# A change to a kernel

A Trainium2 kernel in Tile for eight cores. Each change is traced through the code before it is run; then its result is given, and at the end why.

## The inputs

From the reference program:

~~~python
kernel_name = 'mk_conv_preact_d2_conv_nchw512_e6a6fe'
~~~

The reference program's inputs, by name, type and shape, before any split over the cores:

~~~text
x: bfloat16 [16, 512, 64, 64]
L0_conv_K_w: bfloat16 [49, 512]
L0_conv_K_b: bfloat16 [49]
L0_conv_conv0_w: bfloat16 [512, 512]
L0_conv_conv0_b: bfloat16 [512]
L0_conv_ln_w: bfloat16 [512, 7, 7]
L0_conv_ln_b: bfloat16 [512, 7, 7]
L0_conv_conv1_w: bfloat16 [512, 512]
L0_conv_conv1_b: bfloat16 [512]
L1_conv_WA: bfloat16 [128, 512]
L1_conv_bA: bfloat16 [128]
L1_conv_WB: bfloat16 [128, 512]
L1_conv_bB: bfloat16 [128]
L1_conv_WV: bfloat16 [128, 512]
L1_conv_bV: bfloat16 [128]
L1_conv_WR: bfloat16 [512, 128]
L1_conv_bR: bfloat16 [512]
~~~

## The kernel

This version passes the check below.

~~~python
import numpy as np
from concourse import bass, mybir
from concourse.replica_groups import get_cc_xor_peer_info
F32 = mybir.dt.float32
BF = mybir.dt.bfloat16
ALU = mybir.AluOpType
ACTF = mybir.ActivationFunctionType
AX = mybir.AxisListType
N_CORES = 8
NB = 2
CB = 4
HW = 4096
KK = 49
def input_shard_spec():
    return {"x": (("core_a", "core_b", "hbm"), None, None, None)}
def bc(ap, *shape):
    return ap.to_broadcast(list(shape))
def kernel(tc, ins, outs):
    nc = tc.nc
    out = outs[0].rearrange("b (k p) h w -> b k p (h w)", p=128)
    xin = ins["x"].rearrange("b (k p) h w -> b k p (h w)", p=128)
    eye_np = np.eye(128, dtype=np.float32)
    grp_np = np.kron(np.eye(8), np.ones((16, 16))).astype(np.float32) / 16.0
    m8_np = np.tile(np.eye(8, dtype=np.float32), (16, 1))
    eye_d = nc.inline_tensor(eye_np, name="eyec")
    grp_d = nc.inline_tensor(grp_np, name="grpc")
    m8_d = nc.inline_tensor(m8_np, name="m8c")
    from contextlib import ExitStack
    with ExitStack() as es:
        cst = es.enter_context(tc.sbuf_pool(name="cst", bufs=1))
        big = es.enter_context(tc.sbuf_pool(name="big", bufs=1))
        wrk = es.enter_context(tc.sbuf_pool(name="wrk", bufs=2))
        ps = es.enter_context(tc.psum_pool(name="ps", bufs=1))
        dram = es.enter_context(tc.tile_pool(name="dram", bufs=1, space=bass.MemoryType.DRAM))
        es.enter_context(nc.allow_non_contiguous_dma(reason="small weight loads"))
        ND = 5
        land0 = dram.tile([7, ND, 128, HW // 2], BF, name="land0")
        land1 = [dram.tile([7, 128, HW // 2], BF, name=f"land1{i}") for i in range(3)]
        groups = [list(range(8))]
        def collective(shared, n):
            return tc.collective(replica_groups=groups, shared_outs=shared, sems=n, alternate_barrier_sems=True)
        held = ExitStack()
        es.enter_context(held)
        cc_now = [held.enter_context(collective([land0[:]], ND))]
        def ptile(shape, dt, tag, bufs):
            return ps.tile(shape, dt, name=tag, tag=tag, bufs=bufs)
        eye = cst.tile([128, 128], BF, name="eye")
        eyef = cst.tile([128, 128], F32, name="eyef")
        grp = cst.tile([128, 128], F32, name="grp")
        m8 = cst.tile([128, 8], F32, name="m8")
        grpn = cst.tile([128, 128], F32, name="grpn")
        junk = cst.tile([128, 1024], BF, name="junk")
        zero = cst.tile([128, 1], BF, name="zero")
        nc.vector.memset(zero[:], 0.0)
        onesf = cst.tile([128, 128], F32, name="onesf")
        onesb = cst.tile([128, 128], BF, name="onesb")
        allf = cst.tile([128, 128], F32, name="allf")
        xs_t = [big.tile([128, CB, HW], BF, name=f"x{b}") for b in range(NB)]
        kw_nt = wrk.tile([KK, 512], BF, name="kw_nt", tag="xT", bufs=2)
        nc.sync.dma_start(out=eyef[:], in_=eye_d[:, :])
        nc.sync.dma_start(out=xs_t[0][:, 3, :], in_=xin[0, 3])
        nc.sync.dma_start(out=xs_t[0][:, 0, :], in_=xin[0, 0])
        nc.sync.dma_start(out=grp[:], in_=grp_d[:, :])
        nc.sync.dma_start(out=kw_nt[:], in_=ins["L0_conv_K_w"][:, :])
        nc.sync.dma_start(out=xs_t[0][:, 1, :], in_=xin[0, 1])
        nc.sync.dma_start(out=xs_t[0][:, 2, :], in_=xin[0, 2])
        st_a = big.tile([128, HW], BF, name="st_a", tag="cvn", bufs=2)
        st_b = big.tile([128, 8 * 7 * 64], BF, name="st_b", tag="D", bufs=2)
        kw_n = kw_nt[:]
        w_n = [st_a[:, 2048 * i:2048 * (i + 1)].rearrange("p (o c) -> p o c", c=512) for i in range(2)]
        wabv_n = st_b[:, 512:2048].rearrange("p (i c) -> p i c", c=512)
        wr_n = st_b[:, 2048:2560].rearrange("p (o c) -> p o c", c=128)
        nc.sync.dma_start(out=m8[:], in_=m8_d[:, :])
        for i, wn in enumerate(("L0_conv_conv0_w", "L0_conv_conv1_w")):
            nc.sync.dma_start(out=w_n[i], in_=ins[wn].rearrange("(o p) c -> p o c", p=128))
        def colvec(name):
            t = cst.tile([128, 4], BF, name=name + "_b")
            nc.sync.dma_start(out=t[:], in_=ins[name][:].rearrange("(k p) -> p k", p=128))
            f = cst.tile([128, 4], F32, name=name + "_f")
            nc.vector.tensor_copy(f[:], t[:])
            return f
        b0 = colvec("L0_conv_conv0_b")
        b1 = colvec("L0_conv_conv1_b")
        bR = colvec("L1_conv_bR")
        lnw = cst.tile([128, 4, KK], BF, name="lnw")
        lnb = cst.tile([128, 4, KK], BF, name="lnb")
        nc.sync.dma_start(out=lnw[:], in_=ins["L0_conv_ln_w"].rearrange("(k p) i j -> p k (i j)", p=128))
        nc.sync.dma_start(out=lnb[:], in_=ins["L0_conv_ln_b"].rearrange("(k p) i j -> p k (i j)", p=128))
        babv = cst.tile([1, 384], BF, name="babv")
        for i, n in enumerate(("L1_conv_bA", "L1_conv_bB", "L1_conv_bV")):
            nc.sync.dma_start(out=babv[:, i * 128:(i + 1) * 128], in_=ins[n][:].rearrange("(a m) -> a m", a=1))
        for i, wn in enumerate(("L1_conv_WA", "L1_conv_WB", "L1_conv_WV")):
            nc.sync.dma_start(out=wabv_n[:, i], in_=ins[wn][:, :])
        nc.sync.dma_start(out=wr_n, in_=ins["L1_conv_WR"].rearrange("(o p) c -> p o c", p=128))
        for k in range(CB):
            nc.sync.dma_start(out=xs_t[1][:, k, :], in_=xin[1, k])
        nc.vector.tensor_scalar(grpn[:], grp[:], 1.0 / HW, None, ALU.mult)
        nc.vector.tensor_copy(eye[:], eyef[:])
        nc.vector.memset(onesf[:], 1.0)
        epst = cst.tile([128, 1], F32, name="epst")
        nc.vector.memset(epst[:], 1e-5)
        nc.vector.memset(onesb[:], 1.0)
        nc.vector.memset(allf[:], 1.0 / 128.0)
        def transposed(nat, rows, cols, dst_slice):
            nblk = (cols + 127) // 128
            t = ptile([128, 4, 128], BF, "tp", 2)
            for j in range(nblk):
                nc.tensor.transpose(t[:, j, :rows], nat[:, j * 128:(j + 1) * 128], eye[:rows, :rows])
            nc.scalar.copy(dst_slice, t[:, :nblk, :rows])
        kwT = cst.tile([128, 4, KK], BF, name="kwT")
        w0T = cst.tile([128, 4, 512], BF, name="w0T")
        w1T = cst.tile([128, 4, 512], BF, name="w1T")
        wabvT = cst.tile([128, 4, 384], BF, name="wabvT")
        wrT = cst.tile([128, 512], BF, name="wrT")
        ET = mybir.EngineType
        es.enter_context(tc.manual_schedule(engines={ET.PE, ET.Activation, ET.DVE, ET.SP, ET.Pool}))
        transposed(kw_n, KK, 512, kwT[:])
        def conv_weights():
            for i, dst in enumerate((w0T, w1T)):
                for o in range(4):
                    transposed(w_n[i][:, o], 128, 512, dst[:, :, o * 128:(o + 1) * 128])
        def late_weights():
            for i in range(3):
                transposed(wabv_n[:, i], 128, 512, wabvT[:, :, i * 128:(i + 1) * 128])
            for o in range(4):
                transposed(wr_n[:, o], 128, 128, wrT[:, o * 128:(o + 1) * 128].rearrange("p (a f) -> p a f", a=1))
        def stats_mm(t2, n, gmat):
            pst = ptile([128, 2, n], F32, "tp", 2)
            nc.tensor.matmul(pst[:].rearrange("p a n -> p (a n)"), gmat, t2.rearrange("p a n -> p (a n)"), start=True, stop=True)
            return pst
        def stats_fin(pst, n, m_out, r_out, tagp):
            nc.vector.tensor_copy(m_out, pst[:, 0])
            var = wrk.tile([128, n], F32, name=tagp + "var")
            nc.vector.tensor_tensor(var[:], m_out, m_out, ALU.mult)
            nc.vector.tensor_tensor(var[:], pst[:, 1], var[:], ALU.subtract)
            nc.vector.tensor_scalar(var[:], var[:], 0.0, 1e-5, ALU.max, ALU.add)
            I32 = mybir.dt.int32
            y = wrk.tile([128, n], F32, name=tagp + "y")
            w = wrk.tile([128, n], F32, name=tagp + "w")
            nc.vector.tensor_scalar(y[:].bitcast(I32), var[:].bitcast(I32), 1, None, ALU.arith_shift_right)
            nc.vector.tensor_scalar(y[:].bitcast(I32), y[:].bitcast(I32), -1, 0x5F3759DF, ALU.mult, ALU.add)
            nc.vector.tensor_scalar(var[:], var[:], -0.5, None, ALU.mult)
            for it in range(4):
                nc.vector.tensor_tensor(w[:], y[:], y[:], ALU.mult)
                nc.vector.tensor_tensor(w[:], w[:], var[:], ALU.mult)
                nc.vector.scalar_tensor_tensor(r_out if it == 3 else y[:], w[:], 1.5, y[:], ALU.add, ALU.mult)
        def moments(t2, j, mv):
            nc.vector.tensor_copy(t2[:, 0, j:j + 1], mv[:, 0:1])
            nc.vector.scalar_tensor_tensor(t2[:, 1, j:j + 1], mv[:, 0:1], mv[:, 0:1], mv[:, 1:2], ALU.mult, ALU.add)
        zrow = cst.tile([1, 98], BF, name="zrow")
        nc.vector.memset(zrow[:], 0.0)
        PW = 68
        NR = 9
        PL = NR * PW
        RUN = 8 * PW + 4
        def load(S, k):
            x, m4 = S["x"], S["m4"]
            xp = big.tile([128, 8, NR, PW], BF, name="xp", tag="xp", bufs=2)
            xr = x[:, k, :].rearrange("p (j e w) -> p e j w", e=8, w=64)
            nc.vector.tensor_copy(xp[:, 3:8, 0:8, 4:], xr[:, 0:5])
            nc.vector.tensor_copy(xp[:, 0:3, 1:9, 4:], xr[:, 5:8])
            mk = m4[:, k:k + 1]
            for dst in (xp[:, :, :, 0:4], xp[:, 0:3, 0, 4:], xp[:, 3:8, 8, 4:]):
                zb = bc(zero[:].rearrange("p (a b) -> p a b", a=1) if len(dst.shape) == 3
                        else zero[:].rearrange("p (a b c) -> p a b c", a=1, b=1), *dst.shape)
                nc.vector.tensor_scalar(dst, zb, mk, None, ALU.add)
            xpf = xp[:].rearrange("p a r w -> p (a r w)")
            xs = big.tile([128, 16 * RUN + 8], BF, name="xs", tag="xs", bufs=2)
            def parts(s0, s1):
                for s in range(s0, s1):
                    o0 = (s % 8) * PL + (s // 8) * PW
                    nc.sync.dma_start(out=xs[8 * s:8 * s + 8, :16 * RUN], in_=xpf[:, o0:o0 + RUN])
            return xs, parts
        def taps(S, k, hh):
            GS = S["GS"]
            D = big.tile([128, 8 * 7, 8, 8], BF, name="D", tag="D", bufs=2)
            src = GS[:112, (k * 16 + hh * 8) * 98:(k * 16 + hh * 8 + 8) * 98].rearrange("p (a t) -> p a t", t=14)[:, :, 0:8]
            for c in range(8):
                nc.vector.tensor_scalar(D[:112, :, c, :], src, m8[:112, c:c + 1], None, ALU.mult)
            return D
        def gn1(b, S):
            x = xs_t[b]
            S["t2"] = t2 = wrk.tile([128, 2, CB], F32, name="s1t2")
            if b == 0:
                sa = wrk.tile([128, 2, 4], F32, name="s1sa", bufs=1)
                for i in range(4):
                    for t in range(2):
                        nc.scalar.activation(junk[:], x[:, 3, i * 1024:(i + 1) * 1024], (ACTF.Copy, ACTF.Square)[t],
                                             accum_out=sa[:, t, i:i + 1])
            for k in range(3 if b == 0 else CB):
                st = wrk.tile([128, 8, 6], F32, name="s1st")
                for j in range(8):
                    nc.vector.bn_stats(st[:, j, :], x[:, k, j * 512:(j + 1) * 512])
                    yield
                mv = wrk.tile([128, 2], F32, name="s1mv")
                nc.vector.bn_aggr(mv[:], st[:].rearrange("p a b -> p (a b)"))
                moments(t2, k, mv)
            if b == 0:
                nc.vector.tensor_reduce(t2[:, :, 3], sa[:], AX.X, ALU.add)
                nc.vector.tensor_scalar(t2[:, :, 3], t2[:, :, 3], 1.0 / HW, None, ALU.mult)
        def fill(g, n):
            for _ in range(n):
                next(g, None)
        def front(b, S, more=None):
            x = xs_t[b]
            S["x"] = x
            t2 = S["t2"]
            S["m4"] = m4 = wrk.tile([128, CB], F32, name="m4")
            r4 = wrk.tile([128, CB], F32, name="r4")
            kws = wrk.tile([128, CB, KK], BF, name="kws", bufs=1)
            gt = dram.tile([8 * 64 * 98 + 98], BF, name="gtaps", bufs=2)
            nc.sync.dma_start(out=gt[8 * 64 * 98:].rearrange("(p f) -> p f", p=1), in_=zrow[:])
            G = wrk.tile([128, CB, 7, 14], BF, name="G", bufs=1)
            nc.vector.memset(G[:, :, :, 0:7], 0.0)
            xTs = {}
            def trans(jj):
                tp = ptile([128, 2, 512], BF, "tp", 2)
                for j in range(2):
                    n0 = (jj * 2 + j) * 128
                    for k in range(CB):
                        nc.tensor.transpose(tp[:, j, k * 128:(k + 1) * 128], x[:, k, n0:n0 + 128], eye[:])
                if b == 0:
                    if jj % 8 == 0:
                        xTs["h"] = big.tile([128, 8, 2, 512], BF, name="xTw", tag="xs", bufs=2)
                    xT = xTs["h"][:, jj % 8]
                else:
                    xT = wrk.tile([128, 2, 512], BF, name="xT", tag="xT", bufs=2)[:]
                nc.scalar.copy(xT, tp[:])
                return xT
            if b == 0:
                xT_l = [trans(jj) for jj in range(4)]
            pst = stats_mm(t2[:], CB, grp[:])
            yield 0.5
            stats_fin(pst, CB, m4[:], r4[:], "s1")
            for k in range(CB):
                nc.vector.tensor_scalar(kws[:, k, :], kwT[:, k, :], r4[:, k:k + 1], None, ALU.mult)
            yield 1
            if b == 0:
                xT_l += [trans(jj) for jj in range(4, 8)]
                fill(more, 6)
            L = big.tile([128, 32, KK], F32, name="L", tag="xp", bufs=2)
            for jj in range(4):
                pk = ptile([128, 8, KK], F32, "lg", 3)
                for j in range(8):
                    n0 = (jj * 8 + j) * 128
                    for k in range(CB):
                        nc.tensor.matmul(pk[:, j, :], x[:, k, n0:n0 + 128], kws[:, k, :], start=k == 0, stop=k == 3)
                nc.scalar.copy(L[:, jj * 8:(jj + 1) * 8, :], pk[:])
                yield 0.75
            if b == 0:
                xT_l += [trans(jj) for jj in range(8, 10)]
            m1 = wrk.tile([128, KK], F32, name="m1", bufs=1)
            nc.vector.tensor_reduce(m1[:], L[:].rearrange("p j k -> p k j"), AX.X, ALU.max)
            yield 1.5
            if b == 0:
                xT_l += [trans(jj) for jj in range(10, 14)]
            pm = ptile([KK, 128], F32, "lg", 3)
            nc.tensor.transpose(pm[:], m1[:], eyef[:])
            m49 = wrk.tile([KK, 1], F32, name="m49")
            nc.vector.tensor_reduce(m49[:], pm[:], AX.X, ALU.max)
            dm = wrk.tile([KK, KK], F32, name="dm", bufs=1)
            nc.vector.tensor_scalar(dm[:], eyef[:KK, :KK], m49[:], None, ALU.mult)
            yield 1
            pb = ptile([128, KK], F32, "lg", 3)
            nc.tensor.matmul(pb[:], onesf[:KK, :], dm[:], start=True, stop=True)
            if b == 0:
                xT_l += [trans(jj) for jj in range(14, 16)]
            mb = wrk.tile([128, KK], F32, name="mb", bufs=1)
            nc.vector.tensor_copy(mb[:], pb[:])
            nc.vector.tensor_tensor(L[:], L[:], bc(mb[:].rearrange("p (a k) -> p a k", a=1), 128, 32, KK), ALU.subtract)
            P = wrk.tile([128, 32, KK], BF, name="P", bufs=1)
            nc.scalar.activation(P[:], L[:], ACTF.Exp)
            yield 1.5
            if b == 0:
                conv_weights()
                fill(more, 14)
            else:
                yield None
            tagn = ("lg", 3) if b == 0 else ("cv", 2)
            acc = ptile([128, 5, KK], F32, *(("acc", 1) if b == 0 else tagn))
            xT_n = None if b == 0 else trans(0)
            for jj in range(16):
                xT = xT_l[jj] if b == 0 else xT_n
                if b == 1 and jj < 15:
                    xT_n = trans(jj + 1)
                for j in range(2):
                    jt = jj * 2 + j
                    for k in range(CB):
                        nc.tensor.matmul(acc[:, k, :], xT[:, j, k * 128:(k + 1) * 128], P[:, jt, :],
                                         start=jt == 0 and k == 0, stop=jt == 31, skip_group_check=True)
                    nc.tensor.matmul(acc[:, 4, :], onesb[:], P[:, jt, :], start=False, stop=jt == 31,
                                     skip_group_check=True)
                yield 0.5
            rs = wrk.tile([128, KK], F32, name="rs", bufs=1)
            nc.vector.reciprocal(rs[:], acc[:, 4, :])
            fm = wrk.tile([128, CB, KK], F32, name="fm", bufs=1)
            nc.vector.tensor_tensor(fm[:], acc[:, :4, :], bc(rs[:].rearrange("p (a k) -> p a k", a=1), 128, CB, KK), ALU.mult)
            f = wrk.tile([128, CB, KK], BF, name="f", bufs=1)
            for k in range(CB):
                nc.vector.tensor_scalar(f[:, k, :], fm[:, k, :], m4[:, k:k + 1], r4[:, k:k + 1], ALU.subtract, ALU.mult)
            S["xs0"], parts = load(S, 0)
            parts(0, 14)
            yield 2
            ph = ptile([128, CB, KK], F32, *tagn)
            for o in range(CB):
                for k in range(CB):
                    nc.tensor.matmul(ph[:, o, :], w0T[:, k, o * 128:(o + 1) * 128], f[:, k, :], start=k == 0, stop=k == 3)
            h = wrk.tile([128, CB, KK], F32, name="h", bufs=1)
            nc.vector.tensor_tensor(h[:], ph[:], bc(b0[:].rearrange("p (k a) -> p k a", a=1), 128, CB, KK), ALU.add)
            st = wrk.tile([128, 6], F32, name="lst")
            nc.vector.bn_stats(st[:], h[:].rearrange("p a b -> p (a b)"))
            mv = wrk.tile([128, 2], F32, name="lmv")
            nc.vector.bn_aggr(mv[:], st[:])
            t2 = wrk.tile([128, 2, 1], F32, name="lt2")
            moments(t2, 0, mv)
            yield 2
            g = wrk.tile([128, 1], F32, name="lgm")
            r = wrk.tile([128, 1], F32, name="lgr")
            pst = stats_mm(t2[:], 1, allf[:])
            stats_fin(pst, 1, g[:], r[:], "l")
            nc.vector.tensor_scalar(h[:], h[:], g[:, 0:1], r[:], ALU.subtract, ALU.mult)
            nc.vector.tensor_tensor(h[:], h[:], lnw[:], ALU.mult)
            nc.vector.tensor_tensor(h[:], h[:], lnb[:], ALU.add)
            hr = wrk.tile([128, CB, KK], BF, name="hr", bufs=1)
            nc.vector.tensor_scalar(hr[:], h[:], 0.0, None, ALU.max)
            yield 2.5
            pg = ptile([128, CB, KK], F32, *tagn)
            for o in range(CB):
                for k in range(CB):
                    nc.tensor.matmul(pg[:, o, :], w1T[:, k, o * 128:(o + 1) * 128], hr[:, k, :], start=k == 0, stop=k == 3)
            gf = wrk.tile([128, CB, KK], F32, name="gf", bufs=1)
            nc.vector.tensor_tensor(gf[:], pg[:], bc(b1[:].rearrange("p (k a) -> p k a", a=1), 128, CB, KK), ALU.add)
            for dy in range(7):
                nc.vector.tensor_tensor(G[:, :, :, 13 - dy], gf[:, :, 7 * dy:7 * dy + 7],
                                        bc(r4[:].rearrange("p (k a) -> p k a", a=1), 128, CB, 7), ALU.mult)
            gtv = gt[:8 * 64 * 98].rearrange("(c k g t) -> c k g t", c=8, k=CB, g=16)
            for k in range(CB):
                nc.sync.dma_start(out=gtv[:, k], in_=G[:, k].rearrange("p w t -> p (w t)"))
            S["cy"] = cy = wrk.tile([128, CB], F32, name="cy")
            nc.vector.tensor_reduce(cy[:], G[:].rearrange("p k a w -> p k (a w)"), AX.X, ALU.add)
            nc.vector.scalar_tensor_tensor(cy[:], cy[:], -1.0, m4[:], ALU.mult, ALU.mult)
            if b == 0:
                fill(more, 40)
            yield 2
            S["GS"] = GS = big.tile([128, 64 * 98], BF, name="GS")
            for s in range(14):
                o0 = 13 - s
                (nc.gpsimd if b == 0 and s % 2 else nc.sync).dma_start(
                    out=GS[8 * s:8 * s + 8, :], in_=gt[o0:o0 + 8 * 64 * 98].rearrange("(c f) -> c f", c=8))
            if b == 0:
                late_weights()
            yield 1
        def gn2(S, k0, k1):
            n = k1 - k0
            if k0 == 0:
                S["ws"] = wrk.tile([128, CB, 384], BF, name="ws", bufs=1)
                S["nm"] = wrk.tile([128, CB], BF, name="nm")
            ws, nm = S["ws"], S["nm"]
            t2 = wrk.tile([128, 2, n], F32, name=f"s2t2{n}")
            nc.vector.tensor_reduce(t2[:, 0], S["ysum"][:, k0:k1], AX.X, ALU.add)
            nc.vector.tensor_reduce(t2[:, 1], S["yss"][:, k0:k1], AX.X, ALU.add)
            m = wrk.tile([128, n], F32, name=f"s2m{n}")
            r = wrk.tile([128, n], F32, name=f"s2r{n}")
            pst = stats_mm(t2[:], n, grpn[:])
            stats_fin(pst, n, m[:], r[:], f"s2{n}")
            for k in range(k0, k1):
                nc.vector.tensor_scalar(ws[:, k, :], wabvT[:, k, :], r[:, k - k0:k - k0 + 1], None, ALU.mult)
            nc.vector.tensor_scalar(nm[:, k0:k1], m[:], -1.0, None, ALU.mult)
        def finish_steps(S, k, cvn):
            x, cy, ysum, yss = S["x"], S["cy"], S["ysum"], S["yss"]
            xv = x[:, k, :].rearrange("p (r u w) -> p u r w", u=8, w=64)
            cv = cvn[:].rearrange("p (u r w) -> p u r w", u=8, w=64)
            def square(i):
                for u in (2 * i, 2 * i + 1):
                    nc.scalar.activation(junk[:, :512].rearrange("p (r w) -> p r w", w=64), xv[:, u], ACTF.Square, accum_out=yss[:, k, u:u + 1])
            for i in range(4):
                for u in (2 * i, 2 * i + 1):
                    nc.vector.scalar_tensor_tensor(xv[:, u], cv[:, u], cy[:, k:k + 1], xv[:, u], ALU.add, ALU.add,
                                                   accum_out=ysum[:, k, u:u + 1])
                if i:
                    square(i - 1)
                yield
            square(3)
            if k == 2:
                gn2(S, 0, 3)
        def conv(SS):
            items = [(S, k) for S in SS for k in range(CB)]
            xs_n = SS[0]["xs0"]
            Dn = taps(SS[0], 0, 0)
            fin = iter(())
            yield
            for it, (S, k) in enumerate(items):
                nxt = items[it + 1] if it + 1 < len(items) else None
                xs = xs_n
                cvn = big.tile([128, HW], BF, name="cvn", tag="cvn", bufs=2)
                for G2 in range(8):
                    if G2 % 4 == 0:
                        D = Dn
                    if G2 == 0:
                        Dn = taps(S, k, 1)
                    if G2 == 1 and nxt:
                        xs_n, parts = load(*nxt)
                    if G2 >= 2 and k > 0:
                        next(fin, None)
                    elif G2 in (2, 3):
                        fill(fin, 2 if G2 == 2 else 3)
                    if G2 == 6 and nxt:
                        Dn2 = taps(*nxt, 0)
                    pc = ptile([128, 512], F32, "cv", 2)
                    for w in range(7):
                        for t in range(2):
                            g = 2 * G2 + t
                            st = g * RUN + w + 1
                            nc.tensor.matmul(
                                pc[64 * t:64 * t + 64, :],
                                D[:112, (g % 8) * 7 + w].rearrange("p c u -> p (c u)"),
                                xs[:112, st:st + 8 * PW].rearrange("p (r w) -> p r w", w=PW)[:, :, :64],
                                start=w == 0, stop=w == 6, tile_position=(0, 64 * t), skip_group_check=True)
                    stg = wrk.tile([128, 512], BF, name="stg", bufs=3)
                    nc.scalar.copy(stg[:], pc[:])
                    if 1 <= G2 <= 3 and nxt:
                        parts(5 * G2 - 5, min(5 * G2, 14))
                    for t in range(2):
                        g = 2 * G2 + t
                        (nc.gpsimd if S is SS0 else nc.sync).dma_start(out=cvn[g:128:16, :], in_=stg[64 * t:64 * t + 64, :])
                    if G2 == 7 and nxt:
                        Dn = Dn2
                    yield
                fin = finish_steps(S, k, cvn)
            SS[0]["conv_done"] = True
            for _ in fin:
                yield
        brow = cst.tile([128, 384], BF, name="brow")
        nc.vector.memset(brow[:], 0.0)
        def back(b, S):
            y, ws, nm = S["x"], S["ws"], S["nm"]
            pqs = {}
            def logits(step, k0, k1):
                if k0 == 0:
                    tag, n = ("cv", 2) if b == 1 and step % 5 >= 3 else ("lg", 3)
                    pqs[step] = ptile([128, 3, 128], F32, tag, n)
                pqf = pqs[step][:].rearrange("p a b -> p (a b)")
                for k in range(k0, k1):
                    nc.tensor.matmul(pqf, y[:, k, step * 128:(step + 1) * 128], ws[:, k, :], start=k == 0, stop=False)
            ahead = 5 if b == 1 else 3
            for step in range(ahead):
                logits(step, 0, 3)
            yield 0
            gn2(S, 3, 4)
            yield 1
            def bias_row():
                pbr = ptile([1, 384], F32, "tp", 2)
                for k in range(CB):
                    nc.tensor.matmul(pbr[:], nm[:, k:k + 1], ws[:, k, :], start=k == 0, stop=k == 3)
                nc.vector.tensor_tensor(brow[0:1, :], pbr[:], babv[:], ALU.add)
            yield 0.5
            V = big.tile([128, HW], BF, name="V", tag="xp", bufs=2)
            pgd = ptile([128, 128], F32, "acc", 1)
            st = {}
            vns = {}
            for step in range(35):
                if step < 32:
                    logits(step, 3 if step < ahead else 0, 4)
                    pq = pqs.pop(step)
                    pqf = pq[:].rearrange("p a b -> p (a b)")
                    if step == 0:
                        bias_row()
                    nc.tensor.matmul(pqf, onesb[:], brow[:], start=False, stop=True)
                    nmx = wrk.tile([128, 2], F32, name="nmx", bufs=4)
                    nc.vector.tensor_reduce(nmx[:], pq[:, 1:3, :], AX.X, ALU.max, negate=True)
                    eb = wrk.tile([128, 2, 128], BF, name="eb", bufs=3)
                    sm = wrk.tile([128, 2], F32, name="sm", bufs=4)
                    for t in range(2):
                        nc.scalar.activation(eb[:, t, :], pq[:, 1 + t, :], ACTF.Exp, bias=nmx[:, t:t + 1],
                                             accum_out=sm[:, t:t + 1])
                    st[step] = (pq, eb, sm)
                if 1 <= step <= 32:
                    pq, eb, sm = st[step - 1]
                    j = step - 1
                    if j % 4 == 0:
                        vns[j // 4] = wrk.tile([128, 4, 128], BF, name="vn")
                    rsm = wrk.tile([128, 2], F32, name="rsm", bufs=4)
                    nc.vector.reciprocal(rsm[:], sm[:])
                    a = wrk.tile([128, 128], BF, name="a", bufs=4)
                    if j % 2:
                        nc.scalar.activation(a[:], pq[:, 0, :], ACTF.Copy, scale=rsm[:, 0:1])
                    else:
                        nc.vector.tensor_scalar(a[:], pq[:, 0, :], rsm[:, 0:1], None, ALU.mult)
                    nc.vector.tensor_scalar(vns[j // 4][:, j % 4, :], eb[:, 1, :], rsm[:, 1:2], None, ALU.mult)
                    st[j] = (a, eb)
                if step >= 3:
                    j = step - 3
                    a, eb = st.pop(j)
                    nc.tensor.matmul(pgd[:], a[:], eb[:, 0, :], start=j == 0, stop=j == 31)
                    if j % 4 == 3:
                        tv = ptile([128, 4, 128], BF, "tp", 2)
                        vn = vns.pop(j // 4)
                        for i in range(4):
                            nc.tensor.transpose(tv[:, i, :], vn[:, i, :], eye[:])
                        nc.scalar.copy(V[:, (j // 4) * 512:(j // 4 + 1) * 512], tv[:].rearrange("p a b -> p (a b)"))
                yield 0.12
            gd = wrk.tile([128, 128], BF, name="gd", bufs=1)
            nc.vector.tensor_copy(gd[:], pgd[:])
            pm = ptile([128, 512], F32, "lg", 3)
            nc.tensor.matmul(pm[:], gd[:], wrT[:], start=True, stop=True)
            m2T = wrk.tile([128, 512], BF, name="m2T", bufs=1)
            nc.vector.tensor_copy(m2T[:], pm[:])
            for k in range(CB):
                for j in range(8):
                    tag, n = ("cv", 2) if b == 1 and j % 5 >= 3 else ("lg", 3)
                    po = ptile([128, 512], F32, tag, n)
                    sl = y[:, k, j * 512:(j + 1) * 512]
                    on_act = j % 2 == 1
                    nc.tensor.matmul(po[:], m2T[:, k * 128:(k + 1) * 128], V[:, j * 512:(j + 1) * 512], start=True, stop=not on_act)
                    if on_act:
                        nc.tensor.matmul(po[:], eye[:], sl, start=False, stop=True)
                        nc.scalar.activation(sl, po[:], ACTF.Identity, bias=bR[:, k:k + 1])
                    else:
                        nc.vector.scalar_tensor_tensor(sl, po[:], bR[:, k:k + 1], sl, ALU.add, ALU.add)
                    if b == 1 and k == 0 and j < 4:
                        ship_quarter(j, y)
                    elif j % 4 == 3:
                        ship(b, k, j // 4, y)
                    yield 0.12
        H2 = HW // 2
        CUTS = ((0, 48), (48, 96), (96, 128))
        def piece(i):
            return i // 2, slice((i % 2) * H2, (i % 2 + 1) * H2)
        def increments(arm):
            return sum(bin(get_cc_xor_peer_info(arm.logical + q, q).peer_dma_mask).count("1") for q in range(1, 8))
        def collect(b, i, place, senders=range(1, 8)):
            k, cols = piece(i)
            for q in senders:
                for lo, hi in CUTS:
                    nc.gpsimd.dma_start(out=out[2 * q + b, k][lo:hi, cols], in_=place(q)[lo:hi])
        def send(arm, cc, slot, dst, src):
            pi = get_cc_xor_peer_info(arm.logical, arm.logical % 8)
            cc.remote_dma(dst, src, remote_sem=slot, pid=pi.peer_pid,
                          routing_id=pi.peer_routing_id, dma_engine_mask=pi.peer_dma_mask)
        def in_dram(i):
            return lambda r: land0[r - 1, i]
        def in_x0(r):
            return xs_t[0][:, (r - 1) // 2, ((r - 1) % 2) * H2:((r - 1) % 2 + 1) * H2]
        def arms():
            return tc.SwitchCoreId([mybir.EngineType.Pool], n=128)
        def own(b, i, y):
            k, cols = piece(i)
            nc.gpsimd.dma_start(out=out[b, k][:, cols], in_=y[:, k, cols])
        def ship(b, k, h, y):
            i = 2 * k + h
            cols = piece(i)[1]
            cc = cc_now[0]
            if b == 0:
                place, slot, fresh = in_dram(i), cc.sems[min(i, ND - 1)], i == 0
            else:
                place, slot, fresh = place1[i], cc.sems[i % 4], i == 4
            for arm in arms():
                r = arm.logical % 8
                if r == 0:
                    if b == 0:
                        own(0, i, y)
                    if fresh:
                        cc.wait_entry_barrier(synchronizes=[])
                    if b == 1 or i < ND:
                        cc.wait_inc(slot, increments(arm), acquire=[place(q) for q in range(1, 8)])
                    if b == 1 and i != 3:
                        collect(b, i, place)
                elif b == 1 or i < ND:
                    send(arm, cc, slot, place(r), y[:, k, cols])
            if b == 1 and i == 3:
                held.close()
                cc_now[0] = held.enter_context(collective(shared1, 4))
                for arm in arms():
                    if arm.logical % 8 == 0:
                        collect(1, 3, place1[3])
                        for o in range(4):
                            own(1, o, y)
            if b == 1 and i == 7:
                for arm in arms():
                    if arm.logical % 8 == 0:
                        for o in range(4, 8):
                            own(1, o, y)
        def ship_quarter(s, y):
            cc = cc_now[0]
            cols = slice(512 * s, 512 * (s + 1))
            slot = cc.sems[s and s + 3]
            for arm in arms():
                r = arm.logical % 8
                if r == 0:
                    cc.wait_inc(slot, increments(arm), acquire=[place1[0](q)[:, cols] for q in range(1, 8)])
                    for q in every:
                        nc.gpsimd.dma_start(out=out[2 * q + 1, 0][:, cols], in_=place1[0](q)[:, cols])
                else:
                    send(arm, cc, slot, place1[0](r)[:, cols], y[:, 0, cols])
        def tile_round(cc, i, y):
            k, cols = piece(i)
            for arm in arms():
                r = arm.logical % 8
                if r == 0:
                    cc.wait_entry_barrier(synchronizes=[])
                    cc.wait_inc(cc.sems[-1], increments(arm), acquire=[in_x0(q) for q in range(1, 8)])
                    collect(0, i, in_x0)
                else:
                    send(arm, cc, cc.sems[-1], in_x0(r), y[:, k, cols])
        def on_rank0(*jobs):
            for arm in arms():
                if arm.logical % 8 == 0:
                    for i, senders in jobs:
                        collect(0, i, in_dram(i), senders)
        every = range(1, 8)
        def rest0(y):
            on_rank0((0, every), (1, every))
            held.close()
            for i in (5, 6):
                with collective([y[:]], 1) as cc:
                    on_rank0((i - 3, every))
                    tile_round(cc, i, y)
            on_rank0((4, range(1, 4)))
        def drain(g):
            for _ in g:
                pass
        def weave(main, aux, rate=1.0):
            due = 0.0
            for n in main:
                if n is None:
                    return
                due += n * rate
                while due >= 1.0:
                    next(aux, None)
                    due -= 1.0
        SS = [{}, {}]
        SS0 = SS[0]
        for b in range(NB):
            SS[b]["ysum"] = wrk.tile([128, CB, 8], F32, name="ysum")
            SS[b]["yss"] = wrk.tile([128, CB, 8], F32, name="yss")
        drain(gn1(0, SS[0]))
        g1 = gn1(1, SS[1])
        next(g1)
        drain(front(0, SS[0], g1))
        cs = conv(SS[:1])
        next(cs)
        f1 = front(1, SS[1])
        weave(f1, cs)
        while "conv_done" not in SS[0]:
            next(cs)
        fill(f1, 4)
        for _ in cs:
            fill(f1, 1)
        bk0 = back(0, SS[0])
        for n in (1, 1, 1):
            next(bk0)
            fill(f1, n)
        weave(f1, bk0, 2.5)
        cs = conv(SS[1:])
        next(cs)
        weave(bk0, cs, 1.5)
        rest0(xs_t[0])
        drain(cs)
        xa = [big.tile([128, 4, H2], BF, name=f"la{i}", tag="xs", bufs=2) for i in range(2)]
        ca = [big.tile([128, 2, H2], BF, name=f"lc{i}", tag="cvn", bufs=2) for i in range(2)]
        ga = big.tile([128, 3, H2], BF, name="lg_s", tag="GS")
        def in_xa(r):
            return xa[(r - 1) // 4][:, (r - 1) % 4]
        def in_ca(r):
            return ca[(r - 1) // 2][:, (r - 1) % 2] if r < 5 else ga[:, r - 5]
        def in_land(i):
            return lambda r: land1[i][r - 1]
        place1 = [in_xa, in_ca, in_land(0), in_land(1), in_x0, in_xa, in_land(2), in_ca]
        shared = [xs_t[0][:]] + [t[:] for t in xa + ca + [ga]]
        shared1 = shared + [land1[2][:]]
        cc_now[0] = held.enter_context(collective(shared + [land1[0][:], land1[1][:]], 8))
        on_rank0((4, range(4, 8)))
        tile_round(cc_now[0], 7, xs_t[0])
        drain(back(1, SS[1]))
        held.close()
~~~

## The check

Each version is built for the chip and then run in the instruction-level simulator with its race detector on. The run must end, and the outputs must be finite and agree with the reference within bounds. A version can fail by a data race, a semaphore race, a deadlock, NaN or inf, wrong values, a read of memory that it has not written, or a refusal by the build. The simulator fills memory that was never written with NaN and refuses most reads of bytes that still belong to an earlier tile. Tile gives a tile its slot at its first write; tiles of one tag take their slots in the order in which the code first writes them, while other ready work may be reordered; a deadlock over slots is found when the kernel is built.

## Change 1, to the kernel above

~~~diff
--- before.py
+++ after.py
@@ -35,7 +35,6 @@
         es.enter_context(nc.allow_non_contiguous_dma(reason="small weight loads"))
         ND = 5
         land0 = dram.tile([7, ND, 128, HW // 2], BF, name="land0")
-        land1 = [dram.tile([7, 128, HW // 2], BF, name=f"land1{i}") for i in range(3)]
         groups = [list(range(8))]
         def collective(shared, n):
             return tc.collective(replica_groups=groups, shared_outs=shared, sems=n, alternate_barrier_sems=True)
@@ -517,9 +516,7 @@
                         nc.scalar.activation(sl, po[:], ACTF.Identity, bias=bR[:, k:k + 1])
                     else:
                         nc.vector.scalar_tensor_tensor(sl, po[:], bR[:, k:k + 1], sl, ALU.add, ALU.add)
-                    if b == 1 and k == 0 and j < 4:
-                        ship_quarter(j, y)
-                    elif j % 4 == 3:
+                    if j % 4 == 3:
                         ship(b, k, j // 4, y)
                     yield 0.12
         H2 = HW // 2
@@ -548,60 +545,53 @@
             nc.gpsimd.dma_start(out=out[b, k][:, cols], in_=y[:, k, cols])
         def ship(b, k, h, y):
             i = 2 * k + h
-            cols = piece(i)[1]
+            (ship0, ship1)[b](i, y, y[:, k, piece(i)[1]])
+        def ship0(i, y, src):
             cc = cc_now[0]
-            if b == 0:
-                place, slot, fresh = in_dram(i), cc.sems[min(i, ND - 1)], i == 0
-            else:
-                place, slot, fresh = place1[i], cc.sems[i % 4], i == 4
             for arm in arms():
                 r = arm.logical % 8
                 if r == 0:
-                    if b == 0:
-                        own(0, i, y)
-                    if fresh:
+                    own(0, i, y)
+                    if i == 0:
                         cc.wait_entry_barrier(synchronizes=[])
-                    if b == 1 or i < ND:
-                        cc.wait_inc(slot, increments(arm), acquire=[place(q) for q in range(1, 8)])
-                    if b == 1 and i != 3:
-                        collect(b, i, place)
-                elif b == 1 or i < ND:
-                    send(arm, cc, slot, place(r), y[:, k, cols])
-            if b == 1 and i == 3:
-                held.close()
-                cc_now[0] = held.enter_context(collective(shared1, 4))
-                for arm in arms():
-                    if arm.logical % 8 == 0:
-                        collect(1, 3, place1[3])
-                        for o in range(4):
-                            own(1, o, y)
-            if b == 1 and i == 7:
-                for arm in arms():
-                    if arm.logical % 8 == 0:
-                        for o in range(4, 8):
-                            own(1, o, y)
-        def ship_quarter(s, y):
+                    if i < ND:
+                        cc.wait_inc(cc.sems[i], increments(arm), acquire=[in_dram(i)(q) for q in range(1, 8)])
+                elif i < ND:
+                    send(arm, cc, cc.sems[i], in_dram(i)(r), src)
+        def open_again(arm, cc, i):
+            for q in range(1, 8):
+                pi = get_cc_xor_peer_info(arm.logical, q)
+                cc.remote_sem_update(cc.sems[8 + i % 3], pid=pi.peer_pid, routing_id=pi.peer_routing_id,
+                                     dma_engine_mask=pi.peer_dma_mask & -pi.peer_dma_mask, release=[place1[i](q)])
+        def ship1(i, y, src):
             cc = cc_now[0]
-            cols = slice(512 * s, 512 * (s + 1))
-            slot = cc.sems[s and s + 3]
             for arm in arms():
                 r = arm.logical % 8
                 if r == 0:
-                    cc.wait_inc(slot, increments(arm), acquire=[place1[0](q)[:, cols] for q in range(1, 8)])
-                    for q in every:
-                        nc.gpsimd.dma_start(out=out[2 * q + 1, 0][:, cols], in_=place1[0](q)[:, cols])
+                    if i == 0:
+                        open_again(arm, cc, 2)
+                    cc.wait_inc(cc.sems[i], increments(arm), acquire=[place1[i](q) for q in range(1, 8)])
+                    collect(1, i, place1[i], range(1, 4))
+                    if 1 <= i <= 5:
+                        open_again(arm, cc, i + 2)
+                    collect(1, i, place1[i], range(4, 8))
+                    if i >= 4:
+                        own(1, 2 * i - 8, y)
+                        own(1, 2 * i - 7, y)
                 else:
-                    send(arm, cc, slot, place1[0](r)[:, cols], y[:, 0, cols])
-        def tile_round(cc, i, y):
+                    if i >= 2:
+                        cc.wait_inc(cc.sems[8 + i % 3], 1, block_collective=True)
+                    send(arm, cc, cc.sems[i], place1[i](r), src)
+        def tile_round(cc, i, y, slot=0):
             k, cols = piece(i)
             for arm in arms():
                 r = arm.logical % 8
                 if r == 0:
                     cc.wait_entry_barrier(synchronizes=[])
-                    cc.wait_inc(cc.sems[-1], increments(arm), acquire=[in_x0(q) for q in range(1, 8)])
+                    cc.wait_inc(cc.sems[slot], increments(arm), acquire=[in_x0(q) for q in range(1, 8)])
                     collect(0, i, in_x0)
                 else:
-                    send(arm, cc, cc.sems[-1], in_x0(r), y[:, k, cols])
+                    send(arm, cc, cc.sems[slot], in_x0(r), y[:, k, cols])
         def on_rank0(*jobs):
             for arm in arms():
                 if arm.logical % 8 == 0:
@@ -663,13 +653,10 @@
             return xa[(r - 1) // 4][:, (r - 1) % 4]
         def in_ca(r):
             return ca[(r - 1) // 2][:, (r - 1) % 2] if r < 5 else ga[:, r - 5]
-        def in_land(i):
-            return lambda r: land1[i][r - 1]
-        place1 = [in_xa, in_ca, in_land(0), in_land(1), in_x0, in_xa, in_land(2), in_ca]
+        place1 = [(in_xa, in_ca, in_x0)[i % 3] for i in range(2 * CB)]
         shared = [xs_t[0][:]] + [t[:] for t in xa + ca + [ga]]
-        shared1 = shared + [land1[2][:]]
-        cc_now[0] = held.enter_context(collective(shared + [land1[0][:], land1[1][:]], 8))
+        cc_now[0] = held.enter_context(collective(shared, 12))
         on_rank0((4, range(4, 8)))
-        tile_round(cc_now[0], 7, xs_t[0])
+        tile_round(cc_now[0], 7, xs_t[0], 11)
         drain(back(1, SS[1]))
         held.close()
~~~

### Trace

1. Hunks in order, no judgement.
 - `land1` (three DRAM tiles) is removed.
 - In `back`, the quarter path for `k == 0, j < 4` goes. `ship` is now called at j = 3 and j = 7 of every k, so i = 0..7.
 - `ship` dispatches to `ship0` or `ship1`. `ship0` keeps `land0` and `cc.sems[i]`. `open_again` sends one semaphore update to each peer on `sems[8 + i % 3]`. `ship1` waits, collects, opens and owns. `ship_quarter` goes.
 - `tile_round` takes `slot`, default 0, instead of `sems[-1]`.
 - `place1` becomes a cycle of `in_xa, in_ca, in_x0`. The last collective shares only SBUF tiles and has 12 semaphores; its tile round uses slot 11. The mid-batch close and reopen with `shared1` goes.

2. Names. Is anything removed still used? `land1`, `in_land`, `shared1` and `ship_quarter` occur nowhere else. `ship0`, `ship1`, `open_again` and `place1` are closure names resolved when called. The first `ship` call comes from `bk0` inside the weave, after all the defs; `place1` is first used in `drain(back(1, SS[1]))`, after its assignment. `every` remains for `rest0`. Closed.

3. Batch 0. Old: `own`, barrier at i = 0, wait for i < 5 on `sems[min(i, 4)]`. New: `own(0, i, y)`, barrier at i = 0, `sems[i]` for i < 5. For i = 0..4 the indices are equal; for i = 5, 6, 7 only `own` runs. In the old `ship`, `collect` was batch 1 only; batch 0's stays with `on_rank0` and `tile_round`. `src` is `y[:, k, piece(i)[1]]`, 2048 columns, as before. No change in behaviour.

4. `tile_round`. In `rest0` the collective has one semaphore, so slot 0 is the old `sems[-1]`. In the last collective slot 11 is the last of 12. Data uses 0..7 and credits 8..10, so 11 has no other user. Closed by `collective(shared, 12)`.

5. Places by piece: 0 xa, 1 ca, 2 x0, 3 xa, 4 ca, 5 x0, 6 xa, 7 ca. For r = 1..7, xa gives tile 0 indices 0..3 and tile 1 indices 0..2; ca gives r 1..4 in two tiles and r 5..7 in `ga` 0..2; x0 gives halves of chunks 0..3, ending at chunk 3 first half. All are in bounds, [128, 2048] each, and all lie in `shared`. Tag slots keep their size, and DRAM shrinks.

6. First use of each place. Pieces 0 and 1 are sent without a credit. Is the memory free? xa and ca are in `shared_outs` of the collective, and the old code also sent pieces 0 and 1 there after its entry. x0 is not free at entry: piece 7 of batch 0 lands there by `tile_round`. Piece 2 therefore needs a credit. At i = 0 rank 0 runs `open_again(arm, cc, 2)` with `release=[place1[2](q)]`, i.e. `in_x0(q)`, after `collect(0, 7, in_x0)` in Pool order. The release names exactly the bytes that the collect's three partition cuts read, (0,48), (48,96), (96,128). The peer waits with `if i >= 2: cc.wait_inc(cc.sems[8 + i % 3], 1, ...)`, 8 + 2 = 10 on both sides.

7. Later credits. At step i in 1..5 rank 0 opens i + 2:
 - i = 1 opens 3 (xa, semaphore 8), last read by the collect of piece 0.
 - i = 2 opens 4 (ca, 9), read by the collect of 1.
 - i = 3 opens 5 (x0, 10), read by the collect of 2.
 - i = 4 opens 6 (xa, 8), read by the collect of 3.
 - i = 5 opens 7 (ca, 9), read by the collect of 4.

 The previous reader is in every case both halves of `collect(1, i - 1, ...)`, issued in the step before. The collect of piece i just issued reads another place. DMA issue order would not suffice: the Trainium skill's DMA page says the guarantee is the full completion semaphore. The `release` operand is what ties the update to those reads; its builder body is not printed, but it names the right region for each q.

8. Credit counts. Each peer receives one update for each of 2..7, six in all, two on each of 8, 9, 10, and waits six times for 1. The mask is `mask & -mask`, a single bit, so one increment, by the same popcount rule that `increments` uses for the data. Nothing is left over at the close.

9. Semaphore race on reuse? Take semaphore 8: the increments for 3 and 6 could merge if the second arrived before the wait for the first was met. The opening of 6 stands at rank 0's step 4, after `wait_inc(cc.sems[4], ...)` for all seven senders. A peer's send of 4 follows its own wait for credit 3 and send of 3 on Pool under `manual_schedule`. So wait 3 precedes increment 6. Semaphore 9: opening 7 is at step 5, after all sends of 5, hence after each wait for 4. Semaphore 10: opening 5 is at step 3, after all sends of 3, hence after each wait for 2. Data semaphores 0..7 each serve one piece only. Closed.

10. Could a send pass its credit wait? Wait and send are consecutive in the same Pool arm, and `block_collective=True` is given on the wait. Nothing printed moves the send ahead.

11. Peer addressing. Peers send by `get_cc_xor_peer_info(arm.logical, arm.logical % 8)`, which reaches the group's rank 0. `open_again` uses `(arm.logical, q)` from rank 0, which reaches rank q. `place1[i](q)` is the slot that rank q writes. Consistent.

12. Deadlock? Rank 0 at step 0 sends credit 2 before waiting for data 0, which needs no credit. At step i it waits for data i; that needs credit i, given at step i - 2, or step 0 for i = 2. Credit i + 2 waits only for local collect DMAs whose data has landed. In `ship1` the peers' only `wait_inc` is the one for credits. In batch 1 the compute of `back` uses PE, DVE and ACT, and conv's gpsimd copies belong to batch 0. No cycle. The entry barrier is waited at rank 0 in `tile_round`, before `open_again`.

13. Outputs. Collects run for q 1..3 and 4..7 for each i = 0..7. Own pieces: i = 4 gives 0, 1; 5 gives 2, 3; 6 gives 4, 5; 7 gives 6, 7. At step i all pieces up to i are computed, and 2i - 7 <= i for i <= 7; at i = 7, piece 7 has just been written. All eight appear once. `y` is `xs_t[1]`, not overwritten afterwards.

14. Remote writes beside crossbar transposes can hang a core by the Trainium skill's hang page, but every transpose here is `nc.tensor.transpose`, so none is in flight in the DMA.

15. Weighing. The riskiest new access is the second write into a landing place inside one collective, e.g. piece 3 over piece 0 in xa. It is closed by `release=[place1[i](q)]` with the peer's wait on `sems[8 + i % 3]`. Index, count and ordering all agree. The remaining doubt is the unprinted behaviour of `remote_sem_update` and `block_collective`. The forecast is a pass.

Verdict before the run: it passes the check (chance of passing: 79 in 100).

### Result

The version passed the check.

## Why change 1 passed

A near version failed with a semaphore race:

~~~text
concourse.bass_interp.WorkerRaceCondition: Worker process crashed during simulation: 2 (exit code 1), 3 (exit code 1), 4 (exit code 1), 5 (exit code 1)
Worker 2 raised bass_rust.SemaphoreRace: core 0 (I-9390) increments semaphore 106:collective_5_88 from 81 to 82 and is ordered neither after Pool (I-41952)'s wait for it >= 81 nor after core 0 (I-8789) (incremented it to 81), which that wait counted: on hardware it may land first and be what that wait saw instead.
(The other workers' errors are in this exception's `raised`, and on stderr.)
~~~

From that version to this one:

~~~diff
--- before.py
+++ after.py
@@ -562,5 +562,5 @@
             for q in range(1, 8):
                 pi = get_cc_xor_peer_info(arm.logical, q)
-                cc.remote_sem_update(cc.sems[8], pid=pi.peer_pid, routing_id=pi.peer_routing_id,
+                cc.remote_sem_update(cc.sems[8 + i % 3], pid=pi.peer_pid, routing_id=pi.peer_routing_id,
                                      dma_engine_mask=pi.peer_dma_mask & -pi.peer_dma_mask, release=[place1[i](q)])
         def ship1(i, y, src):
@@ -581,5 +581,5 @@
                 else:
                     if i >= 2:
-                        cc.wait_inc(cc.sems[8], 1, block_collective=True)
+                        cc.wait_inc(cc.sems[8 + i % 3], 1, block_collective=True)
                     send(arm, cc, cc.sems[i], place1[i](r), src)
         def tile_round(cc, i, y, slot=0):
@@ -656,7 +656,7 @@
         place1 = [(in_xa, in_ca, in_x0)[i % 3] for i in range(2 * CB)]
         shared = [xs_t[0][:]] + [t[:] for t in xa + ca + [ga]]
-        cc_now[0] = held.enter_context(collective(shared, 10))
+        cc_now[0] = held.enter_context(collective(shared, 12))
         on_rank0((4, range(4, 8)))
-        tile_round(cc_now[0], 7, xs_t[0], 9)
+        tile_round(cc_now[0], 7, xs_t[0], 11)
         drain(back(1, SS[1]))
         held.close()
~~~

The easiest place to break is the credit from core 0 that lets a peer write again into a landing place. In the near version every credit used `cc.sems[8]`, and each peer waited there with `cc.wait_inc(cc.sems[8], 1, block_collective=True)`.

From i = 1 on, core 0 issues credit i + 2 at step i, behind its first collects of piece i on Pool. Those collects wait for data i, so the sends of piece i and the waits before them are done. The wait for credit i + 1 belongs to a send not yet required. Credits i + 1 and i + 2 could then both be outstanding on one semaphore. The message states this: the increment "from 81 to 82" is ordered neither after the Pool "wait for it >= 81" nor after the increment to 81, so it may be what that wait saw.

`cc.sems[8 + i % 3]` separates them. Pieces 2 and 5 share 10, 3 and 6 share 8, 4 and 7 share 9. Credit i + 3 is issued at step i + 1, after data i + 1 from all seven peers, hence after each peer's blocking wait for credit i, which holds its later sends. `release=[place1[i](q)]` names the bytes that core 0's collect read. The rule, that a remote increment ordered neither after the wait nor after the increments it counted is a race, comes from the message.

On a chip. No chip run of this version is shown, and a pass in the simulator leaves that open.

The trace in hindsight. The forecast was right. Step 9 decided it: for each reused credit semaphore it shows the earlier wait finished before the later increment, the point on which the near version failed.

Step 12 is loose where it says of rank 0 "At step i it waits for data i", and step 9 where it rests the opening of 6 on standing "after `wait_inc(cc.sems[4], ...)`": with no `block_collective`, that `wait_inc` itself holds no engine; the collects of `place1[i]` wait for its data. From step 1 on, the first of those collects stand before `open_again` on Pool, so the conclusions of both steps stand.

Step 10 leaned on `block_collective=True` by name, and step 7 on the unprinted body of `release`; the pass settles both for the simulator only.

To carry over. When remote credits reuse a semaphore, check for each reuse that the later increment is ordered after the earlier wait, for example by data that proves the blocking wait was met, or after the increments that wait counted; two credits with a wait each, ordered in neither way, need separate semaphores.
